# A change to a kernel

A Trainium2 kernel in raw Bass. Each change is traced through the code before it is run; then its result is given, and at the end why.

## The inputs

From the reference program:

~~~python
kernel_name = 'mk_audio_tower_d1_tok_audfeat1024_r4_b59509'
~~~

The reference program's inputs, by name, type and shape:

~~~text
x: float32 [64, 1, 750]
L0_tok_w1: float32 [32, 1, 15]
L0_tok_b1: float32 [32]
L0_tok_w2: float32 [64, 32, 7]
L0_tok_b2: float32 [64]
L0_tok_w3: float32 [256, 64, 9]
L0_tok_b3: float32 [256]
L0_tok_w4: float32 [256, 8, 3]
L0_tok_b4: float32 [256]
L0_tok_w5: float32 [256, 256, 1]
L0_tok_b5: float32 [256]
L0_tok_rope_freqs: float32 [8]
L0_tok_norm_w: float32 [256]
L0_attn_w_qkv: float32 [256, 3072]
L0_attn_w_out: float32 [1024, 256]
L0_attn_b_out: float32 [256]
L0_attn_ln_gamma: float32 [256]
L0_attn_ln_beta: float32 [256]
L0_ffn_Wg: float32 [256, 8]
L0_ffn_W1: float32 [8, 256, 512]
L0_ffn_W2: float32 [8, 512, 256]
~~~

## The kernel

This version passes the check below. Parts that the changes do not touch are left out, as marked.

~~~python
from contextlib import ExitStack
import concourse.bass as bass
from concourse import mybir
F32 = mybir.dt.float32
F32R = mybir.dt.float32r
BF16 = mybir.dt.bfloat16
ALU = mybir.AluOpType
ACT = mybir.ActivationFunctionType
AX = mybir.AxisListType
P = 128
CLIPS = 64
FRAMES = 5
DIM = 256
KC = DIM // P
HEADS, HEAD_DIM = 32, 32
INNER = HEADS * HEAD_DIM
HC = INNER // P
EXPERTS, HIDDEN = 8, 512
HK = HIDDEN // P
Q4 = 4
GROUP_CLIPS = 6
GT = GROUP_CLIPS * FRAMES
GROUPS = -(-CLIPS // GROUP_CLIPS)
STACKS = -(-GROUPS // Q4)
SLOTS = STACKS * P
TOK = GROUPS * GT
FULL_GROUPS = CLIPS // GROUP_CLIPS
REST_CLIPS = CLIPS - FULL_GROUPS * GROUP_CLIPS
C1, K1, S1, PAD1 = 32, 15, 8, 7
PER = 4
WINDOW = S1 * (PER - 1) + K1
L1 = 94
BLOCKS = 24
# ... lines 34 to 36 left out
PAIRS = (K3 + 1) // 2
H2_COLS = (PAD3 + L2) // 2 + 1
PARITIES = 2
BANK = 512
C1_STEP = BANK // CLIPS
C_PARTS = BLOCKS // C1_STEP
PAIR_COUNT = HC // 2
UNITS = STACKS * PAIR_COUNT
DEPTH = 3
SCOLS = 2 * GT
PROJ_BANK = 4
SHARED_PV = 3
OUT_BANK = (7, 3, 0)
TURN_BANK = (7, 7, 7)
UP_BANK = (1, 2, 3, 0)
ACC_BANK = (4, 5)
SHARE_BANK = (6, 7)
FINAL_BANK = (1, 2, 3)
REAL = CLIPS * FRAMES
TILE = GT * Q4
AHEAD = 2
LAG = 2
WARM = (5, 3, 20, 4, 3, 5)
RAW_SLOTS, SPLIT_SLOTS = 4, 3
ECOLS = KC * HIDDEN + HK * DIM
PIECES = 4
PIECE = ECOLS // PIECES
SCALE = float(HEAD_DIM) ** -0.5
PI = 3.14159265358979
TWO_PI_HI, TWO_PI_MID, TWO_PI_LO = 6.28125, 1.9353071693331003e-03, 1.025271e-11
ROUNDER = 12582912.0
LN_EPS, RMS_EPS, ATT_EPS, TOP_EPS = 1e-5, 1e-8, 1e-6, 1e-8
COL_B1, COL_B2, COL_B3, COL_B4, COL_FRAME, COL_FREQ, COL_PHASE, COL_SIGN, SMALL = 0, 1, 2, 4, 6, 7, 39, 71, 103
ROW_NORM, ROW_BOUT, ROW_GAMMA, ROW_BETA, ROW_B5, ROWS = range(6)
def unit_of(u):
    s, p = divmod(u, PAIR_COUNT)
    return s, p, min(Q4, GROUPS - Q4 * s)
def pv_bank(u):
    return 0 if u < SHARED_PV or u == UNITS - 2 else PROJ_BANK
def build(nc, xw, small, w2, w3, w45, rows, consts, w_qkv, w_out, W1, W2, out):
    with ExitStack() as ctx:
        def sb(name, shape, dt=F32, life=ctx):
            return life.enter_context(nc.sbuf_tensor(name, shape, dt))
        def sem(name):
            return ctx.enter_context(nc.semaphore(name))
        with ExitStack() as conv:
# ... lines 83 to 89 left out
            h4 = sb("h4", [P, KC, SLOTS], life=conv)
        raw = sb("raw", [P, RAW_SLOTS, ECOLS])
        w4_s = w45_s[:, 0:KC * 3 * P].rearrange("p (m j o) -> p m j o", m=KC, j=3)
        w5_s = w45_s[:, KC * 3 * P:].rearrange("p (k o) -> p k o", k=KC)
# ... lines 94 to 100 left out
        with ExitStack() as early:
            qkv_hi = sb("qkv_hi", [P, KC, 3 * INNER], F32R, life=early)
            qkv_lo = sb("qkv_lo", [P, KC, 3 * INNER], F32R, life=early)
        exp_hi = sb("exp_hi", [P, SPLIT_SLOTS, ECOLS], F32R)
        exp_lo = sb("exp_lo", [P, SPLIT_SLOTS, ECOLS], F32R)
        with ExitStack() as early:
            qT = sb("qT", [P, HC, TOK], life=early)
# ... lines 108 to 163 left out
        ps = ctx.enter_context(nc.psum_tensor("ps", [P, 8, BANK], F32))
# ... lines 165 to 167 left out
        ld_qkv = [sem(f"ld_qkv{i}") for i in range(6)]
        ld_raw = [sem(f"ld_raw{i}") for i in range(RAW_SLOTS)]
        pad_zero, end_zero = sem("pad_zero"), sem("end_zero")
        const_ready, prob_zero = sem("const_ready"), sem("prob_zero")
        conv1_mm, conv1_act = sem("conv1_mm"), sem("conv1_act")
        conv2_mm, conv2_act = sem("conv2_mm"), sem("conv2_act")
        conv3_mm, conv3_act = sem("conv3_mm"), sem("conv3_act")
        conv4_mm, conv4_act = sem("conv4_mm"), sem("conv4_act")
        conv5_mm, conv5_act = sem("conv5_mm"), sem("conv5_act")
        angle, sines, table_ready = sem("angle"), sem("sines"), sem("table_ready")
        gate_split, zeros_ready = sem("gate_split"), sem("zeros_ready")
        rope_part, rope_y = sem("rope_part"), sem("rope_y")
        squares, rstd_var = sem("squares"), sem("rstd_var")
        root = [sem(f"root{i}") for i in range(4)]
        stat_ready = [None] + [sem(f"stat_ready{i}") for i in range(1, 4)]
        mv_ready = [None] + [sem(f"mv_ready{i}") for i in range(1, 4)]
        h_ready = sem("h_ready")
        xn_ready, xT_mm, xT_high, xT_low = sem("xn_ready"), sem("xT_mm"), sem("xT_high"), sem("xT_low")
        raw_low_pool = sem("raw_low_pool")
        qkv_high, qkv_low, qkv_low_pool = sem("qkv_high"), sem("qkv_low"), sem("qkv_low_pool")
        proj_mm, proj_out = sem("proj_mm"), sem("proj_out")
        score_mm, s_max, s_shift, s_exp = sem("score_mm"), sem("s_max"), sem("s_shift"), sem("s_exp")
        s_sum, s_inv, s_norm, s_turn = sem("s_sum"), sem("s_inv"), sem("s_norm"), sem("s_turn")
        pv_mm, att_high, att_low, att_zero = sem("pv_mm"), sem("att_high"), sem("att_low"), sem("att_zero")
        out_mm, out_read, hb_ready = sem("out_mm"), sem("out_read"), sem("hb_ready")
        raw_high, raw_low = sem("raw_high"), sem("raw_low")
        gate_mm, g_step, g_exp, comb_ready = sem("gate_mm"), sem("g_step"), sem("g_exp"), sem("comb_ready")
        up_mm, relu_done, sq_done = sem("up_mm"), sem("relu_done"), sem("sq_done")
        hid_high, hid_low = sem("hid_high"), sem("hid_low")
        relu_out, down_mm = sem("relu_out"), sem("down_mm")
        sel_ready, root_ready, root_split = sem("sel_ready"), sem("root_ready"), sem("root_split")
        root_turned, spread_ready = sem("root_turned"), sem("spread_ready")
        spread_mm, share_out = sem("spread_mm"), sem("share_out")
        acc_out, final_mm, final_dve, final_act = sem("acc_out"), sem("final_mm"), sem("final_dve"), sem("final_act")
        stored, stored_act = sem("stored"), sem("stored_act")
        def v(s, *halves):
            return ("project", [("v", s, half) for half in halves])
        def qk(p, first=0, end=4):
            return ("project", [(kind, hc) for hc in (2 * p, 2 * p + 1) for kind in "qk"][first:end])
        plan = [v(0, 0), ("turn 1", 1), v(0, 1), ("turn 1", 2), qk(0), qk(1, 0, 1),
                ("scores", 0), qk(1, 1, 4), qk(2, 0, 1),
                ("scores", 1), qk(2, 1, 4), qk(3, 0, 1),
                ("scores", 2), qk(3, 1, 2), ("pv", 0), qk(3, 2, 4),
                ("scores", 3), v(1, 0), ("pv", 1), v(1, 1),
                ("scores", 4), v(2, 0), ("pv", 2), v(2, 1),
                ("scores", 5), ("pv", 3),
                ("scores", 6), ("pv", 4),
# ... lines 215 to 217 left out
                ("scores", 10), ("pv", 8),
                ("scores", 11), ("pv", 9), ("finish", 11), ("out", 0), ("pv", 10), ("pv", 11), ("residual", 0),
                ("normalize", 0), ("out", 1), ("turn 2", 0), ("residual", 1), ("normalize", 1), ("out", 2),
                ("turn 2", 1)]
        items = [it for what, some in plan if what == "project" for it in some]
        item_at = {it: i for i, it in enumerate(items)}
        def done_before(kind, step):
            return sum(what == kind for what, _ in plan[:plan.index(step)])
        piece_order = [4, 5, 0, 2, 1, 3]
        DVE_LOW = 4
        def piece_of(it):
            if it[0] == "v":
                return 4 + it[2]
            return (0 if it[0] == "q" else 2) + it[1] // 4
        split_after = {u: [] for u in range(UNITS)}
        for n in range(PIECES * (1 + SPLIT_SLOTS)):
            split_after[n if n < PIECES else PIECES + 1 + (n - PIECES) // 2].append(divmod(n, PIECES))
        late_first = [(SPLIT_SLOTS + 1, 0), (SPLIT_SLOTS + 1, 1)]
        late_after = {e: [] for e in range(EXPERTS)}
        for e in range(1, EXPERTS - 1):
            if e + 3 < EXPERTS:
                late_after[e] += [(e + 4, 0), (e + 4, 1)]
            if e + 1 >= SPLIT_SLOTS:
                late_after[e] += [(e + 2, 2), (e + 2, 3)]
        split_order = [it for some in (*split_after.values(), late_first, *late_after.values()) for it in some]
        def for_pool(j, piece):
            return j > SPLIT_SLOTS or (1 <= j and piece % 2 == 1)
        high_at = {it: i + 1 for i, it in enumerate(split_order)}
        low_at = {it: sum(for_pool(*o) == for_pool(*it) for o in split_order[:i + 1])
                  for i, it in enumerate(split_order)}
        def down_done(e):
            return KC * (e + 1)
        def steps_of(u):
            at = plan.index(("scores", u))
            end = plan.index(("scores", u + 1)) if u + 1 < UNITS else len(plan)
            return plan[at + 1:end]
        def moving(x, kc, first=0, end=GROUPS):
            return x[:, kc, :].rearrange("p (g t) -> p g t", t=32)[:, first:end, 0:GT]
        def compact(x, s):
            groups = min(Q4, GROUPS - Q4 * s)
            return x[:, :, GT * Q4 * s:GT * (Q4 * s + groups)].rearrange("p k (g t) -> p k g t", t=GT)
        def turned_ps(n, s, bank):
            src = ps[:, bank, 0:KC * P].rearrange("p (k i) -> p k i", k=KC)
            if n == 0:
                return src
            return src.rearrange("p k (g t) -> p k g t", t=32)[:, :, 0:min(Q4, GROUPS - Q4 * s), 0:GT]
        def turned_to(x, n, s):
            return x[:, :, P * s:P * (s + 1)] if n == 0 else compact(x, s)
        def up_at(n):
            return ps[:, UP_BANK[n % HK], 0:REAL]
        def share_ps(e):
            return ps[:, SHARE_BANK[e % 2], 0:REAL]
        def square_at(n):
            return up_at(n) if n >= AHEAD * HK else relu[:, n, :]
        def parts_ready(pe, e, part):
            for piece in (2 * part, 2 * part + 1):
                pe.wait_ge(raw_high, high_at[e + 1, piece])
                pe.wait_ge(raw_low_pool if for_pool(e + 1, piece) else raw_low, low_at[e + 1, piece])
        def pads(x):
            g = x.rearrange("p n (g t) -> p n g t", t=32)
            return g[:, :, 0:GROUPS, GT:], g[:, :, GROUPS, :]
        def product(pe, dst, pairs, start=True):
            for i, ((w_hi, w_lo), (x_hi, x_lo)) in enumerate(pairs):
                pe.matmul(dst, w_hi, x_hi, start=(start and i == 0), stop=False)
                pe.matmul(dst, w_hi, x_lo, start=False, stop=False)
                last = pe.matmul(dst, w_lo, x_hi, start=False, stop=(i == len(pairs) - 1))
            return last
        def att_copy(dst, u):
            s, p, quads = unit_of(u)
            base = pv_bank(u)
            d = dst[:, 2 * p:2 * p + 2, P * s:P * (s + 1)].rearrange("p c (q i) -> p q c i", q=Q4)
            a = ps[:, base:base + Q4, 0:SCOLS].rearrange("p q (c t) -> p q c t", t=GT)
            return d[:, 0:quads, :, 0:GT], a[:, 0:quads]
        out_rows = out.rearrange("b t d -> (b t) d")
        block = ctx.enter_context(nc.Block())
        @block.sync
        def _(sp):
            for c in range(C_PARTS):
                a = slice(P + BANK * c if c else 0, P + BANK * (c + 1))
                sp.dma_start(xw_s[:, a], xw[:, a]).then_inc(ld_x[c], 16)
                if c == 0:
                    sp.dma_start(small_s[:], small).then_inc(ld_small, 16)
            sp.dma_start(w2_s[:], w2).then_inc(ld_w2, 16)
            sp.dma_start(w3_s[:], w3).then_inc(ld_w3, 16)
            qkv_v = w_qkv.rearrange("(k p) n -> p k n", p=P)
            def load_qkv(some):
                for i in some:
                    a = slice(BANK * i, BANK * (i + 1))
                    sp.dma_start(qkv_raw[:, :, a], qkv_v[:, :, a]).then_inc(ld_qkv[i], 16)
            load_qkv(piece_order[0:2])
            sp.dma_start(w45_s[:], w45).then_inc(ld_w45, 16)
            sp.dma_start(rows_s[:].rearrange("p a b -> p (a b)"), rows.broadcast_to([P, ROWS * DIM])).then_inc(ld_rows, 16)
            load_qkv(piece_order[2:6])
            sp.dma_start(consts_s[:], consts).then_inc(ld_consts, 16)
            sp.wait_ge(conv5_mm, STACKS)
            for j in range(EXPERTS + 1):
                slot = j % RAW_SLOTS
                if j >= RAW_SLOTS:
                    for piece in range(PIECES):
                        it = (j - RAW_SLOTS, piece)
                        sp.wait_ge(raw_high, high_at[it])
                        sp.wait_ge(raw_low_pool if for_pool(*it) else raw_low, low_at[it])
                if j == 0:
                    sp.dma_start(raw[:, slot, :].rearrange("p (k d) -> p k d", k=HC),
                                 w_out.rearrange("(k p) d -> p k d", p=P)).then_inc(ld_raw[slot], 32)
                    continue
                e = j - 1
                sp.dma_start(raw[:, slot, 0:KC * HIDDEN].rearrange("p (k n) -> p k n", k=KC),
                             W1[e].rearrange("(k p) n -> p k n", p=P)).then_inc(ld_raw[slot], 16)
                sp.dma_start(raw[:, slot, KC * HIDDEN:].rearrange("p (k n) -> p k n", k=HK),
                             W2[e].rearrange("(k p) n -> p k n", p=P)).then_inc(ld_raw[slot], 16)
            for i in (0, 2):
                sp.wait_ge(final_dve, i // 2 + 1)
                n = min(P, REAL - P * i)
                sp.dma_start(out_rows[P * i:P * i + n, :], out_s[0:n, i, :]).then_inc(stored, 16)
            sp.wait_ge(stored, 32)
            sp.wait_ge(stored_act, 16)
        @block.tensor
        def _(pe):
            def keep_warm(n, bank, columns=BANK):
                for _ in range(n):
                    pe.matmul(ps[:, bank, 0:columns], zeros[:, 0:P], zeros[:, 0:columns], start=True, stop=True)
# ... lines 340 to 360 left out
            for m in range(KC):
                dst = ps[:, 6 + m, 0:FRAMES * CLIPS].rearrange("p (t b) -> p t b", b=CLIPS)
                for odd in range(PARITIES):
                    for j in range(PAIRS):
                        rows_ = slice(0, P if odd or j < PAIRS - 1 else C2)
                        first = S3 * odd // 2 + j
                        frames = FRAMES // 2 + 1 - odd
# ... lines 368 to 388 left out
            def turn(n, s, bank):
                pe.wait_ge(xn_ready, STACKS * n + s + 1)
                for k in range(KC):
                    mm = pe.transpose(ps[:, bank, P * k:P * (k + 1)], xn[:, s, P * k:P * (k + 1)], ident_s)
                mm.then_inc(xT_mm, 1)
            def split_ready(n):
                pe.wait_ge(xT_high, n)
                pe.wait_ge(xT_low, n)
            def project(some):
                for it in some:
                    i = item_at[it]
                    piece = piece_order.index(piece_of(it)) + 1
                    pe.wait_ge(qkv_high, piece)
                    if piece <= DVE_LOW:
                        pe.wait_ge(qkv_low, piece)
                    else:
                        pe.wait_ge(qkv_low_pool, piece - DVE_LOW)
                    if i >= 4:
                        pe.wait_ge(proj_out, i - 3)
                    bank = PROJ_BANK + i % 4
                    if it[0] == "v":
                        _, s, half = it
                        at = 2 * INNER + half * BANK
                        mm = product(pe, ps[:, bank, :],
                                     [((xT_hi[:, k, P * s:P * (s + 1)], xT_lo[:, k, P * s:P * (s + 1)]),
                                       (qkv_hi[:, k, at:at + BANK], qkv_lo[:, k, at:at + BANK])) for k in range(KC)])
                    else:
                        at = (0 if it[0] == "q" else INNER) + it[1] * P
                        mm = product(pe, ps[:, bank, 0:TOK],
                                     [((qkv_hi[:, k, at:at + P], qkv_lo[:, k, at:at + P]),
                                       (moving(xT_hi, k), moving(xT_lo, k))) for k in range(KC)])
                    mm.then_inc(proj_mm, 1)
            def scores(u):
# ... lines 422 to 426 left out
                shared = min(SHARED_PV, done_before("pv", ("scores", u)))
                if shared and u <= SHARED_PV + 2:
                    pe.wait_ge(att_high, shared)
                    pe.wait_ge(att_low, shared)
# ... lines 431 to 433 left out
                for hcl in range(2):
                    for q in range(quads):
                        g = Q4 * s + q
                        for b in range(Q4):
                            rows_ = slice(32 * b, 32 * b + 32)
                            mm = pe.matmul(ps[32 * q:32 * q + GT, b, GT * hcl:GT * (hcl + 1)],
                                           qT[rows_, 2 * p + hcl, GT * g:GT * (g + 1)],
# ... lines 441 to 443 left out
            def pv(u):
                s, p, quads = unit_of(u)
                pe.wait_ge(s_turn, u + 1)
                if p == 0:
                    pe.wait_ge(proj_out, item_at[("v", s, 1)] + 1)
                if quads == Q4 and done_before("out", ("pv", u)):
                    pe.wait_ge(out_read, done_before("out", ("pv", u)))
                if u < SHARED_PV:
                    pe.wait_ge(s_shift, done_before("scores", ("pv", u)))
                elif u == SHARED_PV:
                    pe.wait_ge(proj_out, len(items))
                elif u == UNITS - 2:
                    pe.wait_ge(s_shift, UNITS)
                else:
                    pe.wait_ge(att_high, u if u < UNITS - 2 else u - 1)
                    pe.wait_ge(att_low, u if u < UNITS - 2 else u - 1)
                base = pv_bank(u)
                for hcl in range(2):
# ... lines 462 to 469 left out
            def out_project(s):
                pe.wait_ge(att_high, PAIR_COUNT * (s + 1))
                pe.wait_ge(att_low, PAIR_COUNT * (s + 1))
                if s == 0:
                    pe.wait_ge(raw_high, PIECES)
                    pe.wait_ge(raw_low, PIECES)
                if OUT_BANK[s] == 7:
                    with_quad_3 = min(done_before("pv", ("out", s)), (GROUPS // Q4) * PAIR_COUNT)
                    pe.wait_ge(att_high, with_quad_3)
                    pe.wait_ge(att_low, with_quad_3)
                else:
                    pe.wait_ge(s_shift, UNITS)
                a = slice(P * s, P * (s + 1))
                dst = ps[:, OUT_BANK[s], 0:DIM]
                pe.matmul(dst, ones_s[:], rows_s[0:1, ROW_BOUT, :], start=True, stop=False)
# ... lines 485 to 491 left out
            for what, arg in plan:
                if what == "turn 1":
                    turn(0, arg, arg)
                elif what == "project":
                    if arg[0] == ("q", 0):
                        split_ready(STACKS)
                    if arg[0][0] == "v":
                        split_ready(arg[0][1] + 1)
                    project(arg)
                elif what == "scores":
                    if arg == 0:
                        pe.wait_ge(const_ready, 2)
                    scores(arg)
                elif what == "pv":
                    pv(arg)
                elif what == "turn 2":
                    pe.wait_ge(out_read, 1)
                    if arg:
                        split_ready(STACKS + arg)
                        keep_warm(WARM[4], 5)
                    turn(1, arg, TURN_BANK[arg])
                elif what == "out":
                    out_project(arg)
            def up(e, first=0, end=REAL):
                parts_ready(pe, e, 0)
                slot = e % SPLIT_SLOTS
                for m in range(HK):
                    n = HK * e + m
                    if HK <= n <= AHEAD * HK + HK - 1:
                        pe.wait_ge(relu_out, n - HK + 1)
                    elif n >= HK:
                        pe.wait_ge(hid_low, n - HK + 1)
                    if n == 3:
                        pe.wait_ge(out_read, STACKS)
                    pairs = []
                    for k in range(KC):
                        at = k * HIDDEN + P * m
                        pairs.append(((exp_hi[:, slot, at:at + P], exp_lo[:, slot, at:at + P]),
                                      (xT_hi[:, k, first:end], xT_lo[:, k, first:end])))
                    mm = product(pe, ps[:, UP_BANK[m], first:end], pairs)
                    if end == REAL:
                        mm.then_inc(up_mm, 1)
            def gate(s):
                a = slice(TILE * s, TILE * (s + 1))
                product(pe, ps[0:TILE, SHARE_BANK[0], EXPERTS * s:EXPERTS * (s + 1)],
                        [((xT_hi[:, k, a], xT_lo[:, k, a]), (gate_hi[:, k, :], gate_lo[:, k, :]))
                         for k in range(KC)]).then_inc(gate_mm, 1)
            def turn_roots():
                pe.wait_ge(root_split, 2)
                for s in range(STACKS):
                    mm = pe.transpose(ps[0:2 * EXPERTS, SHARE_BANK[1], TILE * s:TILE * (s + 1)],
                                      croot_rl[0:TILE, s, :].bitcast(F32), ident_s[0:TILE, 0:TILE])
                mm.then_inc(root_turned, 1)
            def spread(e):
                pe.wait_ge(spread_ready, 1)
                if e == 0:
                    pe.wait_ge(sel_ready, 1)
                if 2 <= e < 2 + AHEAD:
                    pe.wait_ge(relu_done, HK * (e - 1))
                elif e >= 2:
                    pe.wait_ge(share_out, e - 2 - AHEAD + 1)
                pe.matmul(share_ps(e), sel_s[0:2 * EXPERTS, e, :], spread_in[0:2 * EXPERTS, 0:REAL],
                          start=True, stop=True).then_inc(spread_mm, 1)
            def down(e, m, some=range(HK)):
                if m == 0:
                    parts_ready(pe, e, 1)
                slot = e % SPLIT_SLOTS
                for k in some:
                    n = HK * e + k
                    pe.wait_ge(hid_high, n + 1)
                    pe.wait_ge(hid_low, n + 1)
                    at = KC * HIDDEN + k * DIM + P * m
                    w_hi, w_lo = exp_hi[:, slot, at:at + P], exp_lo[:, slot, at:at + P]
                    x_hi, x_lo = hid_hi[:, n % (2 * HK), 0:REAL], hid_lo[:, n % (2 * HK), 0:REAL]
                    dst = ps[:, ACC_BANK[m], 0:REAL]
                    pe.matmul(dst, w_hi, x_hi, start=False, stop=False)
                    pe.matmul(dst, w_hi, x_lo, start=False, stop=False)
                    last = (e == EXPERTS - 1 and k == HK - 1)
                    mm = pe.matmul(dst, w_lo, x_hi, start=False, stop=last)
                    if k == HK - 1:
# ... lines 572 to 587 left out
            def turn_out(m):
                pe.wait_ge(acc_out, m + 1)
                for i in range(STACKS):
                    n = min(P, REAL - P * i)
                    mm = pe.transpose(ps[0:n, FINAL_BANK[i], P * m:P * (m + 1)], acc_s[:, m, P * i:P * i + n], ident_s)
                    if m == KC - 1:
                        mm.then_inc(final_mm, 1)
# ... lines 595 to 625 left out
        def _(act):
# ... lines 627 to 664 left out
            def turned(n, s, bank):
                act.wait_ge(xT_mm, STACKS * n + s + 1)
                act.activation(turned_to(xT_hi, n, s), turned_ps(n, s, bank), ACT.Copy).then_inc(xT_high, 1)
            def copy_out(some):
                for it in some:
                    i = item_at[it]
                    act.wait_ge(proj_mm, i + 1)
                    bank = PROJ_BANK + i % 4
                    if it[0] == "v":
                        dst, src = v_s[:, it[1], BANK * it[2]:BANK * (it[2] + 1)], ps[:, bank, :]
                    else:
                        dst, src = (qT if it[0] == "q" else kT)[:, it[1], :], ps[:, bank, 0:TOK]
                    act.activation(dst, src, ACT.Copy).then_inc(proj_out, 1)
            def exponentials(u):
                act.wait_ge(s_shift, u + 1)
                e = prob[:, u % DEPTH, :, 0:GT]
                act.activation(e, e, ACT.Exp, scale=SCALE).then_inc(s_exp, 1)
            def attended(u):
                act.wait_ge(pv_mm, u + 1)
                if u == 0:
                    act.wait_ge(att_zero, 1)
                dst, src = att_copy(att_hi, u)
                act.activation(dst, src, ACT.Copy).then_inc(att_high, 1)
            def split(j, piece):
                act.wait_ge(ld_raw[j % RAW_SLOTS], 32 * (j // RAW_SLOTS + 1))
                if j >= 1:
                    if j <= SPLIT_SLOTS:
                        act.wait_ge(proj_mm, len(items))
                    elif piece < PIECES // 2:
                        act.wait_ge(up_mm, HK * (j - SPLIT_SLOTS))
                    else:
                        act.wait_ge(down_mm, down_done(j - SPLIT_SLOTS - 1))
                a = slice(PIECE * piece, PIECE * (piece + 1))
                dst = wout_hi[:].rearrange("p k d -> p (k d)") if j == 0 else exp_hi[:, (j - 1) % SPLIT_SLOTS, :]
                act.activation(dst[:, a], raw[:, j % RAW_SLOTS, a], ACT.Copy).then_inc(raw_high, 1)
            def follow(steps):
                for what, arg in steps:
                    if what == "project":
                        copy_out(arg)
                    elif what == "turn 1":
                        turned(0, arg, arg)
                    elif what == "pv":
                        attended(arg)
                    elif what == "turn 2":
                        turned(1, arg, TURN_BANK[arg])
            turned(0, 0, 0)
            follow(plan[:plan.index(("scores", 0))])
            for u in range(UNITS):
                exponentials(u)
                follow(steps_of(u))
                for j, piece in split_after[u]:
                    split(j, piece)
            turned(1, 2, TURN_BANK[2])
            act.wait_ge(g_step, 3)
            act.activation(logit[0:TILE], logit[0:TILE], ACT.Exp).then_inc(g_exp, 1)
            for n in range(AHEAD * HK):
                act.wait_ge(up_mm, n + 1)
                act.activation(relu[:, n, :], up_at(n), ACT.Relu).then_inc(relu_out, 1)
                if HK <= n < HK + len(late_first):
                    split(*late_first[n - HK])
            for e in range(EXPERTS):
                for m in range(HK):
                    n = HK * e + m
                    act.wait_ge(relu_done, n + 1)
                    if e >= 2:
                        act.wait_ge(down_mm, down_done(e - 2))
                    act.activation(hid_hi[:, n % (2 * HK), :], relu[:, n % (2 * HK), :], ACT.Square).then_inc(hid_high, 1)
                    act.activation(square_at(n), relu[:, n % (2 * HK), :], ACT.Square).then_inc(sq_done, 1)
                    if m < len(late_after[e]):
                        split(*late_after[e][m])
            for m in range(KC):
                act.wait_ge(down_mm, down_done(EXPERTS - 1) - KC + m + 1)
                act.activation(acc_s[:, m, :], ps[:, ACC_BANK[m], 0:REAL], ACT.Copy).then_inc(acc_out, 1)
            act.wait_ge(final_mm, 2)
            act.activation(out_s[:, 1, :], ps[:, FINAL_BANK[1], 0:DIM], ACT.Copy).then_inc(final_act, 1)
            act.wait_ge(final_act, 1)
            act.dma_start(out_rows[P:2 * P, :], out_s[:, 1, :]).then_inc(stored_act, 16)
        @block.gpsimd
        def _(pool):
            pool.memset(h1[:, 0:CLIPS], 0.0).then_inc(pad_zero, 1)
            pool.memset(h2[:, 0:PAD3 // 2, :], 0.0)
            pool.memset(h2[:, H2_COLS - 1:, :], 0.0).then_inc(pad_zero, 1)
            pool.memset(h3[:, :, 0:FRAMES + 2:FRAMES + 1, :], 0.0).then_inc(pad_zero, 1)
            pool.memset(h4[:], 0.0).then_inc(pad_zero, 1)
            pool.memset(ones_s[:], 1.0).then_inc(const_ready, 1)
            pool.memset(power[:], -0.5)
            pool.memset(half_s[:], 0.5)
            pool.memset(gprob[:], -1.0)
            pool.memset(gfind[:], -1.0)
            pool.memset(prob[:], 0.0).then_inc(prob_zero, 1)
            for n, i in list(enumerate(piece_order))[DVE_LOW:]:
                a = slice(BANK * i, BANK * (i + 1))
                pool.wait_ge(qkv_high, n + 1)
                pool.tensor_tensor(qkv_lo[:, :, a], qkv_raw[:, :, a], qkv_hi[:, :, a].bitcast(F32), ALU.subtract)\
                    .then_inc(qkv_low_pool, 1)
            n_root = [0]
            def inverse_root(kind, s, src, scale, eps):
                pool.tensor_scalar(var[:, kind, s:s + 1], src, scale, eps, ALU.mult, ALU.add).then_inc(rstd_var, 1)
                n_root[0] += 1
                pool.wait_ge(rstd_var, n_root[0])
                pool.tensor_tensor(rstd[:, kind, s:s + 1], var[:, kind, s:s + 1], power[:, 0:1], ALU.pow)\
                    .then_inc(root[kind], 1)
            def rms_root(s):
                pool.wait_ge(squares, s + 1)
                inverse_root(0, s, ssq[:, s:s + 1], 1.0 / DIM, RMS_EPS)
            def ln_root(kind, s):
                pool.wait_ge(mv_ready[kind], s + 1)
                inverse_root(kind, s, mv[:, kind - 1, s, 1:2], 1.0, ATT_EPS if kind == 2 else LN_EPS)
            rms_root(0)
            rms_root(1)
# ... lines 775 to 779 left out
            pool.tensor_copy(maskq_s[:], maskq_f)
            pool.tensor_copy(maskk_s[:], maskk_f).then_inc(const_ready, 1)
            pool.wait_ge(conv5_mm, STACKS)
            pool.tensor_copy(sel_s[:], pick_s[:, :, None].broadcast_to([P, EXPERTS, P])).then_inc(sel_ready, 1)
            pool.wait_ge(qkv_low, DVE_LOW)
            pool.wait_ge(qkv_low_pool, len(piece_order) - DVE_LOW)
            for x in (att_hi, att_lo):
                for pad in pads(x[:].bitcast(F32)):
                    ms = pool.memset(pad, 0.0)
            ms.then_inc(att_zero, 1)
            for s in range(STACKS):
                pool.tensor_tensor(hb[:, s, :], h[:, s, :], rows_s[:, ROW_BETA, :], ALU.add).then_inc(hb_ready, 1)
            def normed(u):
                pool.wait_ge(s_inv, u + 1)
                e = prob[:, u % DEPTH, :, 0:GT]
                pool.tensor_tensor(e, e, ssum[:, u % DEPTH, :, None].broadcast_to([P, Q4 * 2, GT]), ALU.mult)\
                    .then_inc(s_norm, 1)
            def split(j, piece):
                a = slice(PIECE * piece, PIECE * (piece + 1))
                slot = (j - 1) % SPLIT_SLOTS
                pool.wait_ge(raw_high, PIECES * j + piece + 1)
                pool.tensor_tensor(exp_lo[:, slot, a], raw[:, j % RAW_SLOTS, a], exp_hi[:, slot, a].bitcast(F32),
                                   ALU.subtract).then_inc(raw_low_pool, 1)
            for u in range(UNITS):
                if u:
                    normed(u - 1)
                    for j, piece in split_after[u - 1]:
                        if for_pool(j, piece):
                            split(j, piece)
                for what, arg in steps_of(u):
                    if what == "out" and arg < STACKS - 1:
                        ln_root(2, arg)
                    elif what == "residual":
                        ln_root(3, arg)
                    elif what == "finish":
                        normed(arg)
            ln_root(2, 2)
            ln_root(3, 2)
            for j, piece in late_first:
                split(j, piece)
            pool.wait_ge(comb_ready, 1)
            pool.tensor_tensor(croot[0:TILE], comb[0:TILE],
                               half_s[0:TILE, 0:1, None].broadcast_to([TILE, STACKS, EXPERTS]), ALU.pow)\
                .then_inc(root_ready, 1)
            for e in range(EXPERTS):
                for j, piece in late_after[e]:
                    split(j, piece)
        @block.vector
        def _(dve):
# ... lines 829 to 833 left out
            def angle_step(ins):
                n_angle[0] += 1
                ins.then_inc(angle, 1)
                dve.wait_ge(angle, n_angle[0])
# ... lines 838 to 848 left out
            def round_qkv(n):
                a = slice(BANK * piece_order[n], BANK * (piece_order[n] + 1))
                dve.wait_ge(ld_qkv[piece_order[n]], 16)
                dve.tensor_copy(qkv_hi[:, :, a], qkv_raw[:, :, a]).then_inc(qkv_high, 1)
            def rest_qkv(n):
                a = slice(BANK * piece_order[n], BANK * (piece_order[n] + 1))
                dve.wait_ge(qkv_high, n + 1)
                dve.tensor_tensor(qkv_lo[:, :, a], qkv_raw[:, :, a], qkv_hi[:, :, a].bitcast(F32), ALU.subtract)\
                   .then_inc(qkv_low, 1)
# ... lines 858 to 866 left out
            def rope_products(s):
                dve.wait_ge(conv5_act, s + 1)
                x, a, b = (t[:, s, :].rearrange("p (h d) -> p h d", d=16) for t in (x5, ropa, ropb))
                dve.tensor_tensor(a, x, cos_b, ALU.mult).then_inc(rope_part, 1)
                for i in range(2):
                    dve.tensor_tensor(b[:, :, i::2], x[:, :, 1 - i::2], sin_b[:, :, i::2], ALU.mult).then_inc(rope_part, 1)
            def rope_sum(s):
                dve.wait_ge(rope_part, 3 * (s + 1))
                dve.tensor_tensor(ropa[:, s, :], ropa[:, s, :], ropb[:, s, :], ALU.add).then_inc(rope_y, 1)
            def rms(s):
                dve.wait_ge(rope_y, s + 1)
                dve.wait_ge(root[0], s + 1)
                dve.scalar_tensor_tensor(out=h[:, s, :], in0=ropa[:, s, :], scalar=rstd[:, 0, s:s + 1],
                                         in1=rows_s[:, ROW_NORM, :], op0=ALU.mult, op1=ALU.mult).then_inc(h_ready, 1)
            def moments(kind, s, src, ready, count):
                dve.wait_ge(ready, count)
                dve.bn_stats(stats[:, s, :], src[:, s, :]).then_inc(stat_ready[kind], 1)
                dve.wait_ge(stat_ready[kind], s + 1)
                dve.bn_aggr(mv[:, kind - 1, s, :], stats[:, s, :]).then_inc(mv_ready[kind], 1)
            def normalize(kind, s):
                dve.wait_ge(root[kind], s + 1)
                dve.wait_ge(mv_ready[kind], s + 1)
                dve.tensor_scalar(xn[:, s, :], h[:, s, :], mv[:, kind - 1, s, 0:1], rstd[:, kind, s:s + 1],
                                  ALU.subtract, ALU.mult).then_inc(xn_ready, 1)
            def turned(n, s, bank):
                dve.wait_ge(xT_high, STACKS * n + s + 1)
                dve.tensor_tensor(turned_to(xT_lo, n, s), turned_ps(n, s, bank), turned_to(xT_hi, n, s).bitcast(F32),
                                  ALU.subtract).then_inc(xT_low, 1)
# ... lines 895 to 915 left out
            def top(u):
                dve.wait_ge(score_mm, u + 1)
                src = ps[:, 0:Q4, 0:SCOLS].rearrange("p b (c t) -> p b c t", t=GT)
                dve.tensor_reduce(smax[:, u % DEPTH].rearrange("p (b c) -> p b c", b=Q4), src, AX.X, ALU.max).then_inc(s_max, 1)
            def shift(u):
                dve.wait_ge(s_max, u + 1)
                if u == 0:
                    dve.wait_ge(prob_zero, 1)
                if u >= DEPTH:
                    dve.wait_ge(s_turn, u - DEPTH + 1)
                src = ps[:, 0:Q4, 0:SCOLS].rearrange("p b (c t) -> p b c t", t=GT)
                m = smax[:, u % DEPTH].rearrange("p (b c) -> p b c", b=Q4)
                dst = prob[:, u % DEPTH].rearrange("p (b c) t -> p b c t", b=Q4)[:, :, :, 0:GT]
                dve.tensor_tensor(dst, src, m[:, :, :, None].broadcast_to([P, Q4, 2, GT]), ALU.subtract).then_inc(s_shift, 1)
            def sums(u):
                dve.wait_ge(s_exp, u + 1)
                dve.tensor_reduce(ssum[:, u % DEPTH], prob[:, u % DEPTH, :, 0:GT], AX.X, ALU.add).then_inc(s_sum, 1)
            def inverse(u):
                dve.wait_ge(s_sum, u + 1)
                dve.reciprocal(ssum[:, u % DEPTH], ssum[:, u % DEPTH]).then_inc(s_inv, 1)
            def turn_probs(u):
                dve.wait_ge(s_norm, u + 1)
                if u >= DEPTH:
                    dve.wait_ge(pv_mm, u - DEPTH + 1)
                dve.transpose(probT[:, u % DEPTH].rearrange("p c t -> p (c t)"),
                              prob[:, u % DEPTH].rearrange("p c t -> p (c t)")).then_inc(s_turn, 1)
            def attended(u):
                dve.wait_ge(att_high, u + 1)
                (dst, src), (hi, _) = att_copy(att_lo, u), att_copy(att_hi, u)
                dve.tensor_tensor(dst, src, hi.bitcast(F32), ALU.subtract).then_inc(att_low, 1)
            def split(j, piece):
                dve.wait_ge(raw_high, PIECES * j + piece + 1)
                a = slice(PIECE * piece, PIECE * (piece + 1))
                if j == 0:
                    dst, hi = wout_lo[:].rearrange("p k d -> p (k d)"), wout_hi[:].rearrange("p k d -> p (k d)")
                else:
                    dst, hi = exp_lo[:, (j - 1) % SPLIT_SLOTS, :], exp_hi[:, (j - 1) % SPLIT_SLOTS, :]
                dve.tensor_tensor(dst[:, a], raw[:, j % RAW_SLOTS, a], hi[:, a].bitcast(F32), ALU.subtract)\
                   .then_inc(raw_low, 1)
            def centred(s):
                out_s = ps[:, OUT_BANK[s], 0:DIM]
                dve.wait_ge(out_mm, s + 1)
                dve.bn_stats(stats[:, s, :], out_s).then_inc(stat_ready[2], 1)
                dve.wait_ge(stat_ready[2], s + 1)
                dve.bn_aggr(mv[:, 1, s, :], stats[:, s, :]).then_inc(mv_ready[2], 1)
                dve.wait_ge(mv_ready[2], s + 1)
                dve.scalar_tensor_tensor(out=ropa[:, s, :], in0=out_s, scalar=mv[:, 1, s, 0:1],
                                         in1=rows_s[:, ROW_GAMMA, :], op0=ALU.subtract, op1=ALU.mult).then_inc(out_read, 1)
            def residual(s):
                dve.wait_ge(out_read, s + 1)
                dve.wait_ge(root[2], s + 1)
                dve.wait_ge(hb_ready, s + 1)
                dve.scalar_tensor_tensor(out=h[:, s, :], in0=ropa[:, s, :], scalar=rstd[:, 2, s:s + 1],
                                         in1=hb[:, s, :], op0=ALU.mult, op1=ALU.add).then_inc(h_ready, 1)
                moments(3, s, h, h_ready, STACKS + s + 1)
            for u in range(UNITS):
# ... lines 972 to 975 left out
                if u >= 1:
                    inverse(u - 1)
                    for j, piece in split_after[u - 1]:
                        if not for_pool(j, piece):
                            split(j, piece)
                    turn_probs(u - 1)
                for what, arg in steps_of(u):
                    if what == "pv":
                        attended(arg)
                    elif what == "out":
                        centred(arg)
                    elif what == "residual":
                        residual(arg)
                    elif what == "normalize":
                        normalize(3, arg)
                    elif what == "turn 2":
                        turned(1, arg, TURN_BANK[arg])
                    elif what == "finish":
                        sums(arg)
                        inverse(arg)
# ... lines 996 to 999 left out
            def gate():
                n_gate = [0]
                def step(ins):
                    n_gate[0] += 1
                    ins.then_inc(g_step, 1)
                    dve.wait_ge(g_step, n_gate[0])
                def wide(x):
                    return x[0:TILE, :, None].broadcast_to([TILE, STACKS, EXPERTS])
                dve.wait_ge(gate_mm, STACKS)
                step(dve.tensor_copy(logit[0:TILE].rearrange("p s e -> p (s e)"), ps[0:TILE, SHARE_BANK[0], 0:STACKS * EXPERTS]))
                step(dve.tensor_reduce(gmax[0:TILE], logit[0:TILE], AX.X, ALU.max))
                step(dve.tensor_tensor(logit[0:TILE], logit[0:TILE], wide(gmax), ALU.subtract))
                dve.wait_ge(g_exp, 1)
                step(dve.tensor_reduce(gsum[0:TILE], logit[0:TILE], AX.X, ALU.add))
                step(dve.reciprocal(gsum[0:TILE], gsum[0:TILE]))
                probs = gprob[0:TILE, :, 0:EXPERTS]
                step(dve.tensor_tensor(probs, logit[0:TILE], wide(gsum), ALU.mult))
                for s in range(STACKS):
                    step(dve.max(gtop[0:TILE, s, :], gprob[0:TILE, s, 0:EXPERTS]))
                step(dve.tensor_copy(gfind[0:TILE, :, 0:2], gtop[0:TILE, :, 0:2]))
                for s in range(STACKS):
                    step(dve.match_replace(gleft[0:TILE, s, :], gfind[0:TILE, s, :], gprob[0:TILE, s, :], -2.0))
                step(dve.tensor_tensor(comb[0:TILE], gleft[0:TILE, :, 0:EXPERTS], probs, ALU.not_equal))
                step(dve.tensor_tensor(comb[0:TILE], comb[0:TILE], probs, ALU.mult))
                step(dve.tensor_tensor(gsum[0:TILE], gtop[0:TILE, :, 0], gtop[0:TILE, :, 1], ALU.add))
                step(dve.tensor_scalar(gsum[0:TILE], gsum[0:TILE], TOP_EPS, None, ALU.add))
                step(dve.reciprocal(gsum[0:TILE], gsum[0:TILE]))
                dve.tensor_tensor(comb[0:TILE], comb[0:TILE], wide(gsum), ALU.mult).then_inc(comb_ready, 1)
            def rise(n):
                if n < AHEAD * HK:
                    dve.wait_ge(relu_out, n + 1)
                    dve.wait_ge(spread_mm, n // HK + 1)
                    dve.tensor_tensor(relu[:, n, :], share_ps(n // HK), relu[:, n, :], ALU.mult).then_inc(relu_done, 1)
                    return
                e = n // HK
                if n % HK == 0:
                    dve.wait_ge(spread_mm, e + 1)
                    dve.wait_ge(relu_done, HK * (e - 1))
                    dve.tensor_copy(share[:, e % 2, :], share_ps(e)).then_inc(share_out, 1)
                    dve.wait_ge(share_out, e - AHEAD + 1)
                dve.wait_ge(up_mm, n + 1)
                dve.wait_ge(sq_done, n - 2 * HK + 1)
                dve.wait_ge(hid_low, n - 2 * HK + 1)
                dve.scalar_tensor_tensor(out=relu[:, n % (2 * HK), :], in0=up_at(n), scalar=0.0, in1=share[:, e % 2, :],
                                         op0=ALU.max, op1=ALU.mult).then_inc(relu_done, 1)
            def low_part(n):
                dve.wait_ge(sq_done, n + 1)
                dve.wait_ge(hid_high, n + 1)
                if n >= 2 * HK:
                    dve.wait_ge(down_mm, down_done(n // HK - 2))
                dve.tensor_tensor(hid_lo[:, n % (2 * HK), :], square_at(n), hid_hi[:, n % (2 * HK), :].bitcast(F32),
                                  ALU.subtract).then_inc(hid_low, 1)
            gate()
            dve.wait_ge(root_ready, 1)
            dve.tensor_copy(croot_rl[0:TILE, :, 0:EXPERTS], croot[0:TILE]).then_inc(root_split, 1)
            dve.wait_ge(root_split, 1)
            dve.tensor_tensor(croot_rl[0:TILE, :, EXPERTS:], croot[0:TILE],
                              croot_rl[0:TILE, :, 0:EXPERTS].bitcast(F32), ALU.subtract).then_inc(root_split, 1)
            dve.wait_ge(root_turned, 1)
            dve.tensor_copy(spread_in[0:2 * EXPERTS, 0:REAL], ps[0:2 * EXPERTS, SHARE_BANK[1], 0:REAL]).then_inc(spread_ready, 1)
            for n in range(HK * EXPERTS + LAG):
                if n < HK * EXPERTS:
                    rise(n)
                if n >= LAG:
                    low_part(n - LAG)
            for i in (0, 2):
                n = min(P, REAL - P * i)
                dve.wait_ge(final_mm, i + 1)
                dve.tensor_copy(out_s[0:n, i, :], ps[0:n, FINAL_BANK[i], 0:DIM]).then_inc(final_dve, 1)
_OUT = ((CLIPS, FRAMES, DIM), "float32")
def kernel(**inputs):
    import numpy as np
    import concourse.bacc as bacc
    from concourse.bass_utils import run_bass_kernel_spmd
    a = {k: np.ascontiguousarray(v) for k, v in inputs.items()}
    f = np.float32
    arrays = {}
    x = a["x"][:, 0, :]
    padded = np.zeros((CLIPS, PER * S1 * (BLOCKS - 1) + WINDOW + PAD1), f)
    padded[:, PAD1:PAD1 + x.shape[1]] = x
    windows = np.stack([padded[:, PER * S1 * w:PER * S1 * w + WINDOW].T for w in range(BLOCKS)], 1)
    w = np.zeros((WINDOW, PER, C1), f)
    for i in range(PER):
        w[S1 * i:S1 * i + K1, i, :] = a["L0_tok_w1"][:, 0, :].T
    arrays["xw"] = np.concatenate([w.reshape(WINDOW, P), windows.reshape(WINDOW, BLOCKS * CLIPS)], 1)
    slot = np.arange(P)
# ... lines 1086 to 1088 left out
    small[:, COL_SIGN:COL_SIGN + 32] = np.concatenate([np.ones(16, f), np.tile(np.array([-1.0, 1.0], f), 8)])
# ... lines 1090 to 1094 left out
    small[:, COL_B1] = np.tile(a["L0_tok_b1"], PER)
    small[:, COL_B2] = np.tile(a["L0_tok_b2"], 2)
    small[:, COL_B3:COL_B3 + 2] = a["L0_tok_b3"].reshape(KC, P).T
    small[:, COL_B4:COL_B4 + 2] = a["L0_tok_b4"].reshape(KC, P).T
    small[:, COL_FREQ:COL_FREQ + 32] = np.tile(np.repeat(a["L0_tok_rope_freqs"], 2), 2)
# ... lines 1100 to 1121 left out
    pick[:2 * EXPERTS] = np.tile(np.eye(EXPERTS, dtype=f), (2, 1))
# ... lines 1123 to 1129 left out
    for name, value in arrays.items():
        sent[f"in_{name}"] = np.ascontiguousarray(value)
        args.append(nc.dram_tensor(f"in_{name}", value.shape, mybir.dt.from_np(value.dtype), kind="ExternalInput").ap())
    out = nc.dram_tensor("out_tokens", _OUT[0], mybir.dt.from_np(np.dtype(_OUT[1])), kind="ExternalOutput").ap()
    build(nc, *args, out)
    return run_bass_kernel_spmd(nc, [sent], core_ids=[0]).results[0]["out_tokens"]
~~~

## The check

Each version is built for the chip and then run in the instruction-level simulator with its race detector on. The run must end, and the outputs must be finite and agree with the reference within bounds. A version can fail by a data race, a semaphore race, a deadlock, NaN or inf, wrong values, a read of memory that it has not written, or a refusal by the build. The simulator fills memory that was never written with NaN and refuses most reads of bytes that still belong to an earlier tile. The race detector takes semaphore waits and drains, with what follows from them, as order. Queue order serves between TensorE's matmuls and transposes, except in the row-tile case below; on another engine it does not order a compute instruction's write after an earlier compute instruction's read, whatever the distance. It also counts as data races, when nothing orders them, two engines on one PSUM bank and 32-partition quadrant, reads included; two matmuls from different row tiles of one tiling mode into one bank and quadrant; and two Pool instructions in which different Q7 cores both read or both write the same 16 partitions, the cores being counted from each operand's start partition. A wait on an engine's compute instruction covers its earlier compute instructions. Most reads of SBUF or PSUM bytes last written under another tensor's name are refused, padding included.

## Change 1, to the kernel above

~~~diff
--- before.py
+++ after.py
@@ -191,6 +191,7 @@
         pv_mm, att_high, att_low, att_zero = sem("pv_mm"), sem("att_high"), sem("att_low"), sem("att_zero")
         out_mm, out_read, hb_ready = sem("out_mm"), sem("out_read"), sem("hb_ready")
         raw_high, raw_low = sem("raw_high"), sem("raw_low")
+        raw_high_dve = sem("raw_high_dve")
         gate_mm, g_step, g_exp, comb_ready = sem("gate_mm"), sem("g_step"), sem("g_exp"), sem("comb_ready")
         up_mm, relu_done, sq_done = sem("up_mm"), sem("relu_done"), sem("sq_done")
         hid_high, hid_low = sem("hid_high"), sem("hid_low")
@@ -242,7 +243,9 @@
         split_order = [it for some in (*split_after.values(), late_first, *late_after.values()) for it in some]
         def for_pool(j, piece):
             return j > SPLIT_SLOTS or (1 <= j and piece % 2 == 1)
-        high_at = {it: i + 1 for i, it in enumerate(split_order)}
+        def by_dve(j, piece):
+            return j > SPLIT_SLOTS and piece < PIECES // 2
+        high_at = {it: sum(by_dve(*o) == by_dve(*it) for o in split_order[:i + 1]) for i, it in enumerate(split_order)}
         low_at = {it: sum(for_pool(*o) == for_pool(*it) for o in split_order[:i + 1])
                   for i, it in enumerate(split_order)}
         def down_done(e):
@@ -271,7 +274,7 @@
             return up_at(n) if n >= AHEAD * HK else relu[:, n, :]
         def parts_ready(pe, e, part):
             for piece in (2 * part, 2 * part + 1):
-                pe.wait_ge(raw_high, high_at[e + 1, piece])
+                pe.wait_ge(raw_high_dve if by_dve(e + 1, piece) else raw_high, high_at[e + 1, piece])
                 pe.wait_ge(raw_low_pool if for_pool(e + 1, piece) else raw_low, low_at[e + 1, piece])
         def pads(x):
             g = x.rearrange("p n (g t) -> p n g t", t=32)
@@ -315,7 +318,7 @@
                 if j >= RAW_SLOTS:
                     for piece in range(PIECES):
                         it = (j - RAW_SLOTS, piece)
-                        sp.wait_ge(raw_high, high_at[it])
+                        sp.wait_ge(raw_high_dve if by_dve(*it) else raw_high, high_at[it])
                         sp.wait_ge(raw_low_pool if for_pool(*it) else raw_low, low_at[it])
                 if j == 0:
                     sp.dma_start(raw[:, slot, :].rearrange("p (k d) -> p k d", k=HC),
@@ -690,8 +693,6 @@
                 if j >= 1:
                     if j <= SPLIT_SLOTS:
                         act.wait_ge(proj_mm, len(items))
-                    elif piece < PIECES // 2:
-                        act.wait_ge(up_mm, HK * (j - SPLIT_SLOTS))
                     else:
                         act.wait_ge(down_mm, down_done(j - SPLIT_SLOTS - 1))
                 a = slice(PIECE * piece, PIECE * (piece + 1))
@@ -720,8 +721,6 @@
             for n in range(AHEAD * HK):
                 act.wait_ge(up_mm, n + 1)
                 act.activation(relu[:, n, :], up_at(n), ACT.Relu).then_inc(relu_out, 1)
-                if HK <= n < HK + len(late_first):
-                    split(*late_first[n - HK])
             for e in range(EXPERTS):
                 for m in range(HK):
                     n = HK * e + m
@@ -730,7 +729,7 @@
                         act.wait_ge(down_mm, down_done(e - 2))
                     act.activation(hid_hi[:, n % (2 * HK), :], relu[:, n % (2 * HK), :], ACT.Square).then_inc(hid_high, 1)
                     act.activation(square_at(n), relu[:, n % (2 * HK), :], ACT.Square).then_inc(sq_done, 1)
-                    if m < len(late_after[e]):
+                    if m < len(late_after[e]) and not by_dve(*late_after[e][m]):
                         split(*late_after[e][m])
             for m in range(KC):
                 act.wait_ge(down_mm, down_done(EXPERTS - 1) - KC + m + 1)
@@ -797,7 +796,7 @@
             def split(j, piece):
                 a = slice(PIECE * piece, PIECE * (piece + 1))
                 slot = (j - 1) % SPLIT_SLOTS
-                pool.wait_ge(raw_high, PIECES * j + piece + 1)
+                pool.wait_ge(raw_high_dve if by_dve(j, piece) else raw_high, high_at[j, piece])
                 pool.tensor_tensor(exp_lo[:, slot, a], raw[:, j % RAW_SLOTS, a], exp_hi[:, slot, a].bitcast(F32),
                                    ALU.subtract).then_inc(raw_low_pool, 1)
             for u in range(UNITS):
@@ -1049,7 +1048,14 @@
                     dve.wait_ge(down_mm, down_done(n // HK - 2))
                 dve.tensor_tensor(hid_lo[:, n % (2 * HK), :], square_at(n), hid_hi[:, n % (2 * HK), :].bitcast(F32),
                                   ALU.subtract).then_inc(hid_low, 1)
+            def round_late(j, piece):
+                dve.wait_ge(ld_raw[j % RAW_SLOTS], 32 * (j // RAW_SLOTS + 1))
+                dve.wait_ge(up_mm, HK * (j - SPLIT_SLOTS))
+                a = slice(PIECE * piece, PIECE * (piece + 1))
+                dve.tensor_copy(exp_hi[:, (j - 1) % SPLIT_SLOTS, a], raw[:, j % RAW_SLOTS, a]).then_inc(raw_high_dve, 1)
             gate()
+            for j, piece in late_first:
+                round_late(j, piece)
             dve.wait_ge(root_ready, 1)
             dve.tensor_copy(croot_rl[0:TILE, :, 0:EXPERTS], croot[0:TILE]).then_inc(root_split, 1)
             dve.wait_ge(root_split, 1)
@@ -1062,6 +1068,8 @@
                     rise(n)
                 if n >= LAG:
                     low_part(n - LAG)
+                if n < HK * EXPERTS and n % HK < len(late_after[n // HK]) and by_dve(*late_after[n // HK][n % HK]):
+                    round_late(*late_after[n // HK][n % HK])
             for i in (0, 2):
                 n = min(P, REAL - P * i)
                 dve.wait_ge(final_mm, i + 1)
~~~

### Trace

1. Hunks in order.
 - Semaphore list: adds `raw_high_dve`.
 - `high_at`: numbers pieces separately for DVE and ScalarE; `by_dve` is true for j > 3 with piece 0 or 1.
 - `parts_ready`: PE picks the semaphore by `by_dve`.
 - `sp` loader: picks the same way before reusing a `raw` slot.
 - `act.split`: loses the `up_mm` branch.
 - ScalarE relu loop: loses the `late_first` splits.
 - ScalarE expert loop: skips `by_dve` pieces.
 - `pool.split`: waits on the chosen semaphore with `high_at`.
 - DVE: adds `round_late`, which writes `exp_hi` from `raw`, and calls it for `late_first` after `gate()`.
 - DVE main loop: calls `round_late` after `rise` and `low_part`.

2. Constants. GROUPS = 11, STACKS = 3, PAIR_COUNT = 4, UNITS = 12, HK = 4, KC = 2, ECOLS = 1024 + 1024 = 2048, PIECE = 512. Pieces 0 and 1 are the W1 half and pieces 2 and 3 the W2 half.
 `split_after` covers j = 0..3 in order, 16 pieces. `late_first` is (4,0),(4,1).
 `late_after[1]` = (5,0),(5,1).
 `late_after[2]` = (6,0),(6,1),(4,2),(4,3).
 `late_after[3]` = (7,0),(7,1),(5,2),(5,3).
 `late_after[4]` = (8,0),(8,1),(6,2),(6,3).
 The lists for 5 and 6 are (7,2),(7,3) and (8,2),(8,3).

3. Do the new counts match the increments? ScalarE still issues 16 pieces for j = 0..3, giving 1..16, then (4,2) = 17, (4,3) = 18, (5,2) = 19 and so on. DVE issues (4,0) = 1, (4,1) = 2, (5,0) = 3 up to (8,1) = 10, in that order. Each semaphore has one incrementing engine. The unchanged DVE wait `PIECES * j + piece + 1` serves only j ≤ 3, where it still equals `high_at`. The numbering is consistent.

4. Is the new instruction legal? `dve.tensor_copy(exp_hi[...], raw[...])` copies SBUF F32 to an F32R tensor, the same form as `round_qkv` with `qkv_hi` and `qkv_raw`. No PSUM is touched. `raw` is filled by the loader, and `dve.wait_ge(ld_raw[j % RAW_SLOTS], 32 * (j // RAW_SLOTS + 1))` demands 64 for j = 4..7, both DMAs of the second use of a slot, and 96 for j = 8. Nothing unwritten is read.

5. Is the overwrite of `exp_hi` ordered after old readers? For j = 4 the slot is 0, which held expert 0. `up_mm >= 4` means `up(0)` has completed, and `up(0)` waited through `parts_ready` for the low parts of (1,0) and (1,1), so the Pool and DVE readers finished too. The same reasoning gives slot 1 with `up_mm >= 8` and slot 2 with 12. No race there. Refilling `raw` waits for both the high and low copies of each piece, so that side is closed by the loader's two waits.

6. Can the `late_first` call stall? It sits before `root_ready`, and needs `up_mm >= 4` plus the j = 4 load. `up(0)` needs `relu_out` for none of n = 0..3, and at n = 3 `out_read` 3, already done by DVE. In the previous code `root_ready` itself followed Pool's late splits, which followed ScalarE's relu n = 4 and 5, so PE had to reach up n = 5 before `turn_roots`. The PE call order is left out, but that dependency shows 4 was reachable. Closed.

7. DVE loop, e = 1. After n = 4, `round_late(5,0)` needs `up_mm >= 8`. Up n = 4..7 take the branch `pe.wait_ge(relu_out, n - HK + 1)`, i.e. 1..4, supplied by ScalarE's relu loop with no DVE help. The wait is met.

8. DVE loop, e = 2. After n = 8, `round_late(6,0)` needs `up_mm >= 12`. Up n = 8..11 still satisfy `HK <= n <= AHEAD * HK + HK - 1` (11), so they wait for `relu_out` 5..8. The ScalarE loop runs n = 0..7, so it delivers 8. At this point DVE has issued `low_part(6)`, so `hid_low` is 7, and none of these ups requires it. No printed wait blocks it.

9. DVE loop, e = 3. At n = 12 DVE issues `rise(12)`, which needs `up_mm` 13. Up n = 12 takes the other branch, `pe.wait_ge(hid_low, n - HK + 1)` = 9, supplied by `low_part(8)` at trip 10. Then comes `low_part(n - LAG)` = `low_part(10)`, raising `hid_low` to 11. Next the new line is tested: 12 % 4 = 0 < 4 and `late_after[3][0]` = (7,0) is `by_dve`, so `round_late(7,0)` runs with `dve.wait_ge(up_mm, HK * (j - SPLIT_SLOTS))` = 16.

10. Can `up_mm` reach 16 while DVE stands there? The 16th increment belongs to up n = 15, because `mm.then_inc(up_mm, 1)` fires once per n. Up n = 15 first does `pe.wait_ge(hid_low, 12)`. `hid_low` is incremented only by `low_part`, and the 12th increment is `low_part(11)`, issued by DVE in trip n = 13, after `round_late(7,0)` in trip 12. DVE waits for PE and PE waits for DVE: a cycle.

11. Could another path lift either count? `up_mm` 13, 14 and 15 need `hid_low` 9, 10 and 11, all available, so PE stops exactly at 15. No other engine increments either semaphore. The hidden PE call order cannot help, since the wait is inside `up` itself. In the version before, ScalarE carried this wait after issuing the squares of n = 12, and DVE was free to issue `low_part(11)`, whose `sq_done` 12 and `hid_high` 12 were already met; that closes the contrast.

12. Remaining places. ScalarE's (4,2) still waits for `down_done(0)` = 2 on `down_mm`, unchanged. Trip e = 4 would repeat the pattern with `up_mm >= 20` after n = 16: up n = 19 wants `hid_low` 16, while DVE has 15. The removed ScalarE splits took only their own waits along.

13. Weighing. Numbering, coverage, legality and write-after-read order hold. The cycle between `up_mm >= 16` on DVE and `hid_low >= 12` on PE depends on no timing and is met on every schedule, before any output is stored. The forecast is a deadlock in the fourth expert's step.

Verdict before the run: it deadlocks (chance of passing: 2 in 100).

### Result

The version deadlocked.

~~~text
DeadlockException: Deadlock detected!
simulate(): machine quiescent with 30 timeline(s) still parked — deadlock:
  core 0 I-126: parked on SemWait { wait: SyncWait { sync_type: semaphore, id: 201, ant_name: Some("final_dve"), wait_mode: sem_ge_imm, wait_value: Some(1), wait_reg: None }, receive_overhead_ns: 0 }
  core 0 I-1652: parked on SemWait { wait: SyncWait { sync_type: semaphore, id: 189, ant_name: Some("hid_low"), wait_mode: sem_ge_imm, wait_value: Some(12), wait_reg: None }, receive_overhead_ns: 29 }
  core 0 I-2330: parked on SemWait { wait: SyncWait { sync_type: semaphore, id: 186, ant_name: Some("relu_done"), wait_mode: sem_ge_imm, wait_value: Some(14), wait_reg: None }, receive_overhead_ns: 4 }
  core 0 I-2571: parked on SemWait { wait: SyncWait { sync_type: semaphore, id: 180, ant_name: Some("raw_high_dve"), wait_mode: sem_ge_imm, wait_value: Some(7), wait_reg: None }, receive_overhead_ns: 35 }
[cut]
~~~

## Trying a fix

Steps 9 and 10 found this cycle. The message shows PE at `hid_low` 12, ScalarE at `relu_done` 14 and Pool at `raw_high_dve` 7 for (7,0); DVE's own line is cut. `round_late(7,0)` has to follow `low_part(11)`, as its (8,0) counterpart must follow `low_part(15)`.

~~~diff
--- before.py
+++ after.py
@@ -1069,6 +1069,7 @@
                 if n >= LAG:
                     low_part(n - LAG)
-                if n < HK * EXPERTS and n % HK < len(late_after[n // HK]) and by_dve(*late_after[n // HK][n % HK]):
-                    round_late(*late_after[n // HK][n % HK])
+                e, m = divmod(n - 1, HK)
+                if 0 <= e < EXPERTS and m < len(late_after[e]) and by_dve(*late_after[e][m]):
+                    round_late(*late_after[e][m])
             for i in (0, 2):
                 n = min(P, REAL - P * i)
~~~

Rounding moves one trip later: (7,0) follows `low_part(11)`, which supplies `hid_low` 12 for the up that gives `up_mm` 16; (8,0) follows `low_part(15)` and meets 20 likewise. Order and counts on `raw_high_dve` stay. The remaining risk is the left-out PE call order: something before those ups could want a later DVE step. The old ScalarE wait after n = 12 left little room for that, so passing is likely. Chance of passing: 91 in 100.

The patched version passed the check.

The run confirms that the cycle is gone and the later calls complete; the patched version was not run on a chip. The patch cures the fault: counts and piece order stay, and each `round_late` in the main loop comes one trip later; the `late_first` calls do not move. (7,0) and (8,0) now stand at exactly the `hid_low` needed, 12 and 16. The forecast's point on PE's left-out call order was argued, not read.

## Why change 1 failed

DVE runs its stream in order, so a wait at its head blocks every later increment from it.

In the starting kernel the same `up_mm` wait sat in ScalarE's `split`, which left DVE free to issue `low_part(11)`.

A chip would be harmed too: the wait cycle is in the program, and the Trainium skill's page "Debugging Trainium Hangs" names unsatisfiable semaphore waits as a usual cause of hangs.

The trace in hindsight. Steps 9 to 11 decided it, and they hold. Steps 6 and 11 touch PE's left-out call order; step 6 argues round it from the earlier `root_ready` chain, and step 11 needs only the wait printed inside `up`. The result settles the doubts of steps 6 to 8: the parked waits fit a DVE that got past the late-first calls, (5,0) and (6,0). The second place named in step 12, (8,0) after n = 16 with `hid_low` 15 against 16, was not reached in the failing run. In the patched version (8,0) comes after n = 17, where `low_part(15)` has been issued.

To carry over. When a copy with its wait moves to another in-order engine, check at its new place whether what it waits for needs an increment that this engine issues only later; here compare the `hid_low` reached in that DVE trip with the one needed by the last `up` of the awaited expert.
